# A change to a kernel

A Trainium2 kernel in raw Bass. Each change is traced through the code before it is run; then its result is given, and at the end why.

## The inputs

From the reference program:

~~~python
kernel_name = 'mk_adaln_d1_jaxref_r8_c25e7c'
_drawn_inputs = setup_inputs
def setup_inputs(seed: int=0):
    np.random.seed(seed)
    _w = jnp.asarray
    def _L0_attn_setup():
        import jax, jax.numpy as jnp
        import numpy as np
        import math
        N, S, E, H = (4, 512, 128, 16)
        D = E // H
        key = jax.random.key(seed)
        ks = jax.random.split(key, 9)
        w = 1.0 / math.sqrt(E)
        mk = lambda k, shape: jax.random.normal(k, shape, jnp.float32) * w
        return {'x': jax.random.normal(ks[0], (N, S, E), jnp.float32), 'Wq': mk(ks[1], (E, E)), 'bq': mk(ks[2], (E,)), 'Wk': mk(ks[3], (E, E)), 'bk': mk(ks[4], (E,)), 'Wv': mk(ks[5], (E, E)), 'bv': mk(ks[6], (E,)), 'Wo': mk(ks[7], (E, E)), 'bo': mk(ks[8], (E,))}
    _L0_attn_in = _L0_attn_setup()
    def _L0_ffn_setup():
        import jax, jax.numpy as jnp
        import numpy as np
        B, S, DIM = (4, 256, 128)
        E, K, HID = (8, 2, 512)
        key = jax.random.key(seed)
        ks = jax.random.split(key, 8)
        init = lambda k, sh: jax.random.normal(k, sh, jnp.float32) * 0.02
        return {'x': jax.random.normal(ks[0], (B, S, DIM), jnp.float32), 'gate_w': init(ks[1], (DIM, E)), 'gate_b': jnp.zeros((E,), jnp.float32), 'w1': init(ks[2], (E, DIM, HID)), 'b1': jnp.zeros((E, HID), jnp.float32), 'w2': init(ks[3], (E, HID, DIM)), 'b2': jnp.zeros((E, DIM), jnp.float32), 'ws1': init(ks[4], (DIM, HID)), 'bs1': jnp.zeros((HID,), jnp.float32), 'ws2': init(ks[5], (HID, DIM)), 'bs2': jnp.zeros((DIM,), jnp.float32)}
    _L0_ffn_in = _L0_ffn_setup()
    _L0_c = _w((lambda *s: np.random.randn(*s).astype(np.float32) * 0.05)(8, 128))
    _L0_wmod = _w((lambda *s: np.random.randn(*s).astype(np.float32) * 0.05)(128, 6 * 128) * 128 ** (-0.5))
    _d = {'L0_attn_x': _L0_attn_in['x'], 'L0_attn_Wq': _L0_attn_in['Wq'], 'L0_attn_bq': _L0_attn_in['bq'], 'L0_attn_Wk': _L0_attn_in['Wk'], 'L0_attn_bk': _L0_attn_in['bk'], 'L0_attn_Wv': _L0_attn_in['Wv'], 'L0_attn_bv': _L0_attn_in['bv'], 'L0_attn_Wo': _L0_attn_in['Wo'], 'L0_attn_bo': _L0_attn_in['bo'], 'L0_ffn_gate_w': _L0_ffn_in['gate_w'], 'L0_ffn_gate_b': _L0_ffn_in['gate_b'], 'L0_ffn_w1': _L0_ffn_in['w1'], 'L0_ffn_b1': _L0_ffn_in['b1'], 'L0_ffn_w2': _L0_ffn_in['w2'], 'L0_ffn_b2': _L0_ffn_in['b2'], 'L0_ffn_ws1': _L0_ffn_in['ws1'], 'L0_ffn_bs1': _L0_ffn_in['bs1'], 'L0_ffn_ws2': _L0_ffn_in['ws2'], 'L0_ffn_bs2': _L0_ffn_in['bs2'], 'L0_c': _L0_c, 'L0_wmod': _L0_wmod}
    _x0 = _d['L0_attn_x']
    _d['L0_attn_x'] = jax.random.normal(jax.random.fold_in(jax.random.key(seed), 1), (8, 1024, 128), dtype=_x0.dtype)
    del _x0
    return _d
def setup_inputs(seed=0):
    import zlib
    import numpy as np
    out = dict(_drawn_inputs(seed))
    spreads = {'L0_ffn_gate_b': (0.0, 0.568),
     'L0_ffn_b1': (0.0, 0.8),
     'L0_ffn_b2': (0.0, 0.475),
     'L0_ffn_bs1': (0.0, 0.8),
     'L0_ffn_bs2': (0.0, 0.337)}
    factors = {'L0_attn_bq': 8.0,
     'L0_attn_bk': 7.775,
     'L0_attn_bv': 7.572,
     'L0_ffn_gate_w': 3.375,
     'L0_ffn_w1': 5.98,
     'L0_ffn_w2': 5.471,
     'L0_ffn_ws1': 4.24,
     'L0_ffn_ws2': 3.907}
    for name, (base, spread) in spreads.items():
        noise = np.random.default_rng([zlib.crc32(name.encode()), seed]).standard_normal(out[name].shape)
        drawn = base * np.exp(spread * noise) if base else spread * noise
        out[name] = jnp.asarray(drawn.astype(out[name].dtype))
    for name, factor in factors.items():
        out[name] = (out[name] * factor).astype(out[name].dtype)
    return out
~~~

## The kernel

This version passes the check below. Parts that the changes do not touch are left out, as marked.

~~~python
from contextlib import ExitStack
import concourse.bass as bass
from concourse import mybir
F32, F32R, I32 = mybir.dt.float32, mybir.dt.float32r, mybir.dt.int32
ALU = mybir.AluOpType
ACT = mybir.ActivationFunctionType
AX = mybir.AxisListType
NB, S, E = 8, 1024, 128
P = 128
H, D = 16, 8
HH = H * H
C = S // P
CU = C // 2
SCALE = 1.0 / D ** 0.5
EPS = 1e-5
NX, HID = 8, 512
HC = HID // P
BT = 256
Q = BT // P
GROUPS = (2, 4, 2)
G = len(GROUPS)
FIRST = [sum(GROUPS[:g]) for g in range(G + 1)]
ALL = 2 * NB * S // BT + NX - 1
full_after = lambda batches: (2 * batches * S - NX * (BT - 1)) // BT
begun_after = lambda batches: (2 * batches * S + NX * (BT - 1)) // BT
READY = [full_after(FIRST[g + 1]) for g in range(G - 1)] + [ALL]
ROW = E + 2
SPARE = ALL * BT
def flat(ap):
    return ap.rearrange("p a b -> p (a b)")
def need(engine, semaphore, count):
    if not isinstance(count, int) or count > 0:
        engine.wait_ge(semaphore, count)
def moments(nc, dve, stats, mean, tmp, var, ln_v, base, ready):
    total, gap, squares = tmp
    dve.wait_ge(ln_v, base)
    nc.vector.tensor_tensor(total, stats[:, :, 1], stats[:, :, 4], ALU.add)
    nc.vector.tensor_tensor(gap, stats[:, :, 1], stats[:, :, 4], ALU.subtract)
    nc.vector.tensor_tensor(squares, stats[:, :, 2], stats[:, :, 5], ALU.add).then_inc(ln_v, 1)
    dve.wait_ge(ln_v, base + 1)
    nc.vector.tensor_scalar(mean, total, 0.5, None, ALU.mult)
    nc.vector.scalar_tensor_tensor(gap, gap, 0.25, gap, ALU.mult, ALU.mult)
    nc.vector.tensor_scalar(squares, squares, 1.0 / E, EPS, ALU.mult, ALU.add).then_inc(ln_v, 1)
    dve.wait_ge(ln_v, base + 2)
    nc.vector.tensor_tensor(var, gap, squares, ALU.add).then_inc(ready, 1)
def attend(nc, io, scr, kept, ps):
    with ExitStack() as ctx:
        sb = lambda n, s, d=F32: ctx.enter_context(nc.sbuf_tensor("attend_" + n, s, d))
        sem = lambda n: ctx.enter_context(nc.semaphore("attend_" + n))
        mod, ident, rows, share = (kept[k] for k in ("mod", "ident", "rows", "share"))
        cT, sig, silu = sb("cT", [P, NB]), sb("sig", [P, NB]), sb("silu", [P, NB])
        blanked = sem("slots_blanked")
        wo, bo, wo_in = sb("woT", [P, E]), sb("bo_rows", [P, E]), sem("wo_in")
        modT = sb("modT", [4 * NB, E])
        wmod, raw = sb("wmod", [P, 6, E]), sb("raw_mod", [P, 6, NB])
        sgn, mag = sb("sgn", [P, 2, NB]), sb("mag", [P, 2, NB])
        wqkv, bqkv = sb("w_qkv", [P, 4 * E]), sb("b_qkv", [P, 4 * E])
        b_round, b_rest, b_next = sb("b_round", [P, 4 * E], F32R), sb("b_rest", [P, 4 * E]), sb("b_next", [P, 4 * E], F32R)
        b_parts = sb("b_parts", [P, 4 * E], F32R)
        bog_round, bog_rest, bog_next = (sb(f"bog_{n}", [P, NB * E], d) for n, d in (("round", F32R), ("rest", F32), ("next", F32R)))
        ident_in, kept_in, bog_p, bog_a = sem("ident_in"), sem("kept_in"), sem("bog_p"), sem("bog_a")
        bog, parts = flat(kept["bog"][:, :, :]), kept["bog_parts"]
        x = [sb(f"x{b}", [P, C, E]) for b in range(2)]
        stats, moment, eps = sb("stats", [P, C, 6]), sb("moment", [P, C, 2]), sb("eps", [P, 1])
        std, rstd, offset = (sb(n, [P, C]) for n in ("std", "rstd", "offset"))
        table, table_a = sb("table", [P, 1]), sem("table_a")
        shift = [sb(f"shift{b}", [P, 2, 1]) for b in range(2)]
        hT = sb("hT", [P, S])
        qkv = [sb(f"qkv{b}", [P, C, 3 * E]) for b in range(2)]
        parts_of = lambda c: (0, E, 2 * E) if c % CU == CU - 1 else (E, 2 * E, 0)
        columns_of = lambda c: slice(E, 4 * E) if c % CU == CU - 1 else slice(0, 3 * E)
        QK_RING = CU
        qk_prod = [sb(f"qk_prod{r}", [P, D, H, H]) for r in range(QK_RING)]
        pv_pool = sb("pv_prod_pool", [P, H, H, D])
        DVE_PV = CU - 1
        pv_dve = [sb(f"pv_prod_dve{r}", [P, H, D, H]) for r in range(DVE_PV)]
        top, less = sb("row_max", [P, CU * H]), sb("less_max", [P, CU, HH])
        prob_sb = [sb(f"prob_last{g}", [P, HH]) for g in range(2)]
        total, recip = sb("row_sum", [P, CU * H]), sb("row_recip", [P, CU * H])
        sums = sb("sums", [P, DVE_PV, E])
        out = [sb(f"out{b}", [P, H, C, D]) for b in range(2)]
        wqkv_in, bqkv_in = sem("wqkv_in"), sem("bqkv_in")
        small_in, wmod_in, exp_c, silu_v = sem("small_in"), sem("wmod_in"), sem("exp_neg_c"), sem("silu_v")
        mod_mm, mod_v, mod_tr, modT_v, mod_stored, rows_in = sem("mod_mm"), sem("mod_v"), sem("mod_tr"), sem("modT_v"), sem("mod_stored"), sem("rows_in")
        x_in = [sem(f"x_in{b}") for b in range(2)]
        stats_v, var_ready, std_ready, rstd_v, scale_v, bias_v = (
            sem("stats_v"), sem("var_ready"), sem("std_ready"), sem("rstd_v"), sem("scale_v"), sem("bias_v"))
        xn_ready, xt_mm, hT_done, shift_a = sem("xn_ready"), sem("xt_mm"), sem("hT_done"), sem("shift_a")
        qkv_mm, qkv_copied = sem("qkv_mm"), sem("qkv_copied")
        qk_prod_ready, qk_summed = sem("qk_prod_ready"), sem("qk_summed")
        top_v, less_v, prob_a, total_v, recip_v = (
            sem("row_max_v"), sem("less_max_v"), sem("prob_a"), sem("row_sum_v"), sem("row_recip_v"))
        pv_prod_ready, pv_summed = sem("pv_prod_ready"), sem("pv_summed")
        pv_mult_v, pv_sum_v, norm_v = sem("pv_mult_v"), sem("pv_sum_v"), sem("norm_v")
        stored = [sem(f"out_stored{b}") for b in range(2)]
        score = [ps[:, 2 * g:2 * g + 2, :].rearrange("p a (b s) -> p (a b) s", b=2) for g in range(2)]
        q_acc = [ps[:, 4 + j, 0:3 * E] for j in range(2)]
        t_acc, o_acc = ps[:, 6, :], ps[:, 7, 0:E]
        x_dram = io["x"].rearrange("n (p c) e -> n p c e", c=C)
        o_dram = scr["o"].rearrange("n h (p x) -> n p h x", p=P)
        block = ctx.enter_context(nc.Block())
        def steps(engine, batch):
            for b in range(2):
                batch(b, b)
            with engine.Fori(1, NB // 2 - 1) as i:
                for b in range(2):
                    batch(2 * i + b, b)
            for b in range(2):
                batch(NB - 2 + b, b, more=b == 0)
        @block.sync
        def _(sp):
            sp.dma_start(ident[:, :], io["ident"]).then_inc(ident_in, 16)
            sp.dma_start(cT[:, :], io["cT"]).then_inc(small_in, 16)
            sp.dma_start(wqkv[:, :], io["w_qkv"]).then_inc(wqkv_in, 16)
            sp.dma_start(x[0][:, :, :], x_dram[0]).then_inc(x_in[0], 16)
            sp.dma_start(flat(wmod[:, :, :]), io["wmod"]).then_inc(wmod_in, 16)
            sp.dma_start(bqkv[:, :], io["b_qkv"].partition_broadcast(P)).then_inc(bqkv_in, 16)
            sp.dma_start(x[1][:, :, :], x_dram[1]).then_inc(x_in[1], 16)
            sp.dma_start(bo[:, :], io["bo"].partition_broadcast(P)).then_inc(wo_in, 16)
            sp.dma_start(wo[:, :], io["WoT"]).then_inc(wo_in, 16)
            sp.wait_ge(modT_v, 1)
            for j in range(2):
                sp.dma_start(scr["mod"][j], modT[3 * j * NB:3 * j * NB + NB, :]).then_inc(mod_stored, 16)
            sp.wait_ge(mod_stored, 32)
            sp.dma_start(rows[:, :, :, :].rearrange("p j n e -> p (j n e)"),
                         scr["mod"].rearrange("j n p -> (j n p)").partition_broadcast(P)).then_inc(rows_in, 16)
            for name in ("turn_w", "upper", "token_ids", "ws1", "bs1T", "position"):
                sp.dma_start(kept[name][:, :] if name != "token_ids" else flat(kept[name][:, :, :]), io[name]).then_inc(kept_in, 16)
            for name in ("gate_b", "rank", "block_starts", "experts", "bs2"):
                sp.dma_start(kept[name][:, :], io[name].partition_broadcast(P)).then_inc(kept_in, 16)
            sp.dma_start(kept["ws2"][:, :, :], io["ws2"].rearrange("(c p) d -> p c d", p=P)).then_inc(kept_in, 16)
            sp.dma_start(flat(kept["b1T"][:, :, :]), io["b1T"]).then_inc(kept_in, 16)
            for i in range(8):
                part = slice(i * SPARE // 8, (i + 1) * SPARE // 8)
                sp.dma_start(scr["slots"][part], io["blank"][part]).then_inc(blanked, 16)
            def batch(t, b, more=True):
                if more:
                    sp.wait_ge(xt_mm, 2 * t + 2)
                    sp.dma_start(x[b][:, :, :], x_dram[t + 2]).then_inc(x_in[b], 16)
                sp.wait_ge(norm_v, 2 * t + 2)
                sp.dma_start(o_dram[t], out[b][:, :, :, :].rearrange("p h c d -> p h (c d)")).then_inc(stored[b], 16)
            with sp.Fori(0, NB // 2 - 1) as i:
                for b in range(2):
                    batch(2 * i + b, b)
            for b in range(2):
                sp.wait_ge(stored[b], 16)
            for n in range(2):
                sp.dma_start(kept["xin"][n], x_dram[n]).then_inc(kept_in, 16)
                sp.dma_start(kept["o"][n], scr["o"].rearrange("n h (r c e) -> n (h r) c e", c=C, e=E)[n]).then_inc(kept_in, 16)
            for b in range(2):
                batch(NB - 2 + b, b, more=False)
            sp.wait_ge(kept_in, 16 * (13 + 4))
            for b in range(2):
                sp.wait_ge(stored[b], NB // 2 * 16)
            sp.wait_ge(blanked, 8 * 16)
            sp.wait_ge(rows_in, 16)
        @block.gpsimd
        def _(pool):
            def score_products(t, b, g, js=range(CU)):
                for j in js:
                    c = g * CU + j
                    k = (2 * t + g) * CU + j
                    pool.wait_ge(qkv_copied, t * C + c + 1)
                    need(pool, qk_summed, k - QK_RING + 1)
                    at_q, at_k, _ = parts_of(c)
                    q = qkv[b][:, c, at_q:at_q + E].rearrange("p (d h) -> p d h", d=D)
                    kk = qkv[b][:, c, at_k:at_k + E].rearrange("p (d h) -> p d h", d=D)
                    nc.gpsimd.tensor_tensor(
                        qk_prod[c % QK_RING][:, :, :, :],
                        q.unsqueeze(3).to_broadcast([P, D, H, H]), kk.unsqueeze(2).to_broadcast([P, D, H, H]),
                        ALU.mult).then_inc(qk_prod_ready, 1)
            def value_products(t, b, g):
                v = 2 * t + g
                c = g * CU + CU - 1
                pool.wait_ge(prob_a, 2 * v + 1)
                pool.wait_ge(qkv_copied, t * C + c + 1)
                need(pool, pv_summed, v)
                pr = prob_sb[g][:, :].rearrange("p (q k) -> p k q", q=H)
                at_v = parts_of(c)[2]
                val = qkv[b][:, c, at_v:at_v + E].rearrange("p (k d) -> p k d", k=H)
                nc.gpsimd.tensor_tensor(
                    pv_pool[:, :, :, :],
                    pr.unsqueeze(3).to_broadcast([P, H, H, D]), val.unsqueeze(2).to_broadcast([P, H, H, D]),
                    ALU.mult).then_inc(pv_prod_ready, 1)
            def batch(t, b, more=True):
                score_products(t, b, 1)
                value_products(t, b, 0)
                if more:
                    score_products(t + 1, 1 - b, 0)
                value_products(t, b, 1)
            score_products(0, 0, 0)
            steps(pool, batch)
            pool.wait_ge(rows_in, 16)
            pool.wait_ge(wo_in, 32)
            for dst, source in ((kept["bog"], bo), (kept["wog"], wo)):
                nc.gpsimd.tensor_tensor(dst[:, :, :], rows[:, 0, :, :],
                                        source[:, :].unsqueeze(1).to_broadcast([P, NB, E]), ALU.mult).then_inc(bog_p, 1)
            pool.wait_ge(bog_a, 1)
            nc.gpsimd.tensor_tensor(bog_rest[:, :], bog, bog_round[:, :].bitcast(F32), ALU.subtract).then_inc(bog_p, 1)
            pool.wait_ge(bog_a, 2)
            nc.gpsimd.tensor_tensor(parts[64:96, :], bog_rest[64:96, :], bog_next[64:96, :].bitcast(F32), ALU.subtract)
        @block.scalar
        def _(act):
            act.wait_ge(small_in, 16)
            nc.scalar.activation(sig[:, :], cT[:, :], ACT.Exp, scale=-1.0).then_inc(exp_c, 1)
            def deviation(t):
                act.wait_ge(var_ready, t + 1)
                nc.scalar.activation(std[:, :], moment[:, :, 1], ACT.Sqrt, bias=eps[:, 0:1]).then_inc(std_ready, 1)
            def shifts(t, b):
                nc.scalar.activation(shift[b][:, :, :], mod[:, 0:2, bass.ds(t, 1)], ACT.Identity).then_inc(shift_a, 1)
            def normalise(t, b):
                act.wait_ge(scale_v, t + 1)
                for c in range(C):
                    last = nc.scalar.activation(x[b][:, c, :], x[b][:, c, :], ACT.Identity,
                                                bias=offset[:, c:c + 1], scale=rstd[:, c:c + 1])
                last.then_inc(xn_ready, 1)
            def modulate(t, b):
                for r in range(2):
                    act.wait_ge(xt_mm, 2 * t + r + 1)
                    act.wait_ge(shift_a, t + 1)
                    need(act, qkv_mm, t * C)
                    nc.scalar.activation(hT[:, r * 512:r * 512 + 512], t_acc, ACT.Identity,
                                         bias=shift[b][:, 0, :], scale=shift[b][:, 1, :]).then_inc(hT_done, 1)
            def copy_qkv(t, b, cs):
                for c in cs:
                    need(act, pv_mult_v, DVE_PV * (2 * t - 2))
                    need(act, pv_prod_ready, 2 * t - 2)
                    act.wait_ge(qkv_mm, t * C + c + 1)
                    nc.scalar.activation(qkv[b][:, c, :], q_acc[c % 2], ACT.Identity).then_inc(qkv_copied, 1)
            def probabilities(t, g):
                v = 2 * t + g
                act.wait_ge(less_v, v + 1)
                need(act, pv_prod_ready, v - 1)
                nc.scalar.activation(prob_sb[g][:, :], less[:, CU - 1, :], ACT.Exp, scale=SCALE).then_inc(prob_a, 1)
                nc.scalar.activation(score[g][:, 0:DVE_PV, :], less[:, 0:DVE_PV, :], ACT.Exp,
                                     scale=SCALE).then_inc(prob_a, 1)
# ... lines 237 to 278 left out
        def _(dve):
# ... lines 280 to 289 left out
            def statistics(t, b, full):
                dve.wait_ge(x_in[b], full)
                need(dve, std_ready, t)
                for c in range(C):
                    last = nc.vector.bn_stats(stats[:, c, :], x[b][:, c, :])
                last.then_inc(stats_v, 1)
            def aggregates():
                for c in range(C):
                    last = nc.vector.bn_aggr(moment[:, c, :], stats[:, c, :])
                last.then_inc(var_ready, 1)
            def scales(t, b):
                dve.wait_ge(std_ready, t + 1)
                need(dve, xn_ready, t)
                nc.vector.reciprocal(rstd[:, :], std[:, :]).then_inc(rstd_v, 1)
                dve.wait_ge(rstd_v, t + 1)
                nc.vector.scalar_tensor_tensor(offset[:, :], moment[:, :, 0], -1.0, rstd[:, :],
                                               ALU.mult, ALU.mult).then_inc(scale_v, 1)
            def row_max(t, g):
                v = 2 * t + g
                dve.wait_ge(qk_summed, CU * v + CU)
                rows = score[g].rearrange("p c (q k) -> p (c q) k", q=H)
                nc.vector.tensor_reduce(top[:, :], rows, AX.X, ALU.max).then_inc(top_v, 1)
                dve.wait_ge(top_v, v + 1)
                nc.vector.tensor_tensor(less[:, :, :].rearrange("p c (q k) -> p (c q) k", q=H), rows,
                                        top[:, :].unsqueeze(2).to_broadcast([P, CU * H, H]),
                                        ALU.subtract).then_inc(less_v, 1)
            def row_sum(t, g):
                v = 2 * t + g
                dve.wait_ge(prob_a, 2 * v + 2)
                nc.vector.tensor_reduce(total[:, 0:DVE_PV * H],
                                        score[g][:, 0:DVE_PV, :].rearrange("p c (q k) -> p (c q) k", q=H),
                                        AX.X, ALU.add)
                nc.vector.tensor_reduce(total[:, DVE_PV * H:CU * H],
                                        prob_sb[g][:, :].rearrange("p (q k) -> p q k", q=H),
                                        AX.X, ALU.add).then_inc(total_v, 1)
            def values(t, b, g):
                v = 2 * t + g
                def product(j):
                    c = g * CU + j
                    pr = score[g][:, j, :].rearrange("p (q k) -> p q k", q=H)
                    dve.wait_ge(qkv_copied, t * C + c + 1)
                    at_v = parts_of(c)[2]
                    val = qkv[b][:, c, at_v:at_v + E].rearrange("p (d k) -> p d k", d=D)
                    nc.vector.tensor_tensor(pv_dve[j][:, :, :, :],
                                            pr.unsqueeze(2).to_broadcast([P, H, D, H]),
                                            val.unsqueeze(1).to_broadcast([P, H, D, H]),
                                            ALU.mult).then_inc(pv_mult_v, 1)
                def reduction(j):
                    dve.wait_ge(pv_mult_v, DVE_PV * v + j + 1)
                    nc.vector.tensor_reduce(sums[:, j, :].rearrange("p (q d) -> p q d", q=H), pv_dve[j][:, :, :, :],
                                            AX.X, ALU.add).then_inc(pv_sum_v, 1)
# ... lines 341 to 348 left out
            def divide(t, b, g, full):
                v = 2 * t + g
                need(dve, stored[b], full)
                dve.wait_ge(pv_sum_v, DVE_PV * v + DVE_PV)
                dve.wait_ge(recip_v, v + 1)
                r = recip[:, :].rearrange("p (c q) -> p c q", c=CU).unsqueeze(3).to_broadcast([P, CU, H, D])
                o = out[b][:, :, g * CU:g * CU + CU, :].rearrange("p q c d -> p c q d")
                nc.vector.tensor_tensor(o[:, 0:DVE_PV], sums[:, :, :].rearrange("p c (q d) -> p c q d", q=H),
                                        r[:, 0:DVE_PV], ALU.mult)
                dve.wait_ge(pv_summed, v + 1)
                nc.vector.tensor_tensor(o[:, DVE_PV], o_acc.rearrange("p (q d) -> p q d", q=H), r[:, DVE_PV],
                                        ALU.mult).then_inc(norm_v, 1)
            def batch(t, b, more=True, far=True, i=None):
                i = t // 2 if isinstance(t, int) else i
                row_max(t, 0)
                if isinstance(t, int) and t == 0:
                    pass
                elif b == 1:
                    divide(t - 1, 0, 1, 16 * i)
                else:
                    divide(t - 1, 1, 1, 16 * i - 16)
                row_sum(t, 0)
# ... lines 371 to 413 left out
            aggregates()
            scales(1, 1)
            for b in range(2):
                batch(b, b)
            with dve.Fori(1, NB // 2 - 1) as i:
                for b in range(2):
                    batch(2 * i + b, b, i=i)
            for b in range(2):
                batch(NB - 2 + b, b, more=b == 0, far=False)
            divide(NB - 1, 1, 1, NB // 2 * 16 - 16)
        @block.tensor
        def _(pe):
            pe.wait_ge(wmod_in, 16)
            pe.wait_ge(silu_v, 3)
            for j in range(6):
                last = nc.tensor.matmul(t_acc[:, j * NB:j * NB + NB], wmod[:, j, :], silu[:, :], start=True, stop=True)
            last.then_inc(mod_mm, 1)
            pe.wait_ge(silu_v, 4)
            def turn(t, b):
                for r in range(2):
                    pe.wait_ge(xn_ready, t + 1)
                    need(pe, hT_done, 2 * t + r)
                    for j in range(CU):
                        last = nc.tensor.transpose(t_acc[:, j * P:j * P + P], x[b][:, r * CU + j, :], ident[:, :])
                    last.then_inc(xt_mm, 1)
            def project(t, cs):
                for c in cs:
                    k = t * C + c
                    if c % CU == 0:
                        pe.wait_ge(hT_done, 2 * t + c // CU + 1)
                    need(pe, qkv_copied, k - 1)
                    nc.tensor.matmul(q_acc[c % 2], hT[:, c * P:c * P + P], wqkv[:, columns_of(c)],
                                     start=True, stop=False)
                    nc.tensor.matmul(q_acc[c % 2], share[:, :], b_parts[:, columns_of(c)],
                                     start=False, stop=True).then_inc(qkv_mm, 1)
            def sum_scores(t, b, g, js):
                v = 2 * t + g
                need(pe, pv_mult_v, DVE_PV * (v - 1))
                for j in js:
                    c = g * CU + j
                    pe.wait_ge(qk_prod_ready, CU * v + j + 1)
                    for d in range(D):
                        last = nc.tensor.matmul(score[g][:, j, :], ident[:, :],
                                                flat(qk_prod[c % QK_RING][:, d, :, :]), start=d == 0, stop=d == D - 1)
                    last.then_inc(qk_summed, 1)
            def sum_values(t, g):
                v = 2 * t + g
                pe.wait_ge(pv_prod_ready, v + 1)
                need(pe, norm_v, v)
                for k in range(H):
                    last = nc.tensor.matmul(o_acc, ident[:, :], flat(pv_pool[:, k, :, :]),
                                            start=k == 0, stop=k == H - 1)
                last.then_inc(pv_summed, 1)
            def batch(t, b, more=True):
                if more:
                    turn(t + 1, 1 - b)
                sum_scores(t, b, 1, range(2))
                if more:
                    project(t + 1, range(2))
                sum_scores(t, b, 1, range(2, CU))
                sum_values(t, 0)
                if more:
                    project(t + 1, range(2, CU + 1))
                    for j in range(CU):
                        sum_scores(t + 1, 1 - b, 0, range(j, j + 1))
                        if j != 2:
                            k = CU + 1 + j - (j > 2)
                            project(t + 1, range(k, k + 1))
                sum_values(t, 1)
            pe.wait_ge(mod_v, 6)
            pe.wait_ge(ident_in, 16)
            nc.tensor.transpose(ps[0:4 * NB, 7, 0:E], flat(mod[:, 2:6, :]), ident[:, :]).then_inc(mod_tr, 1)
            turn(0, 0)
            pe.wait_ge(wqkv_in, 16)
            pe.wait_ge(bias_v, 6)
            project(0, range(C))
            sum_scores(0, 0, 0, range(CU))
            steps(pe, batch)
def feed(nc, io, scr, kept, ps):
    STRIPS, SC, W = 2 * NB, C // 2, S // 2
    TH = [n * C for n in GROUPS]
    TM = max(TH)
    group_of = lambda u: sum(u // 2 >= f for f in FIRST[1:G])
    window_of = lambda m: sum(m >= r for r in READY[:G - 1])
    RH = 10
    RX, RW, RU, RY = 6, 5, 3, 4
    with ExitStack() as ctx:
        sb = lambda n, s, d=F32: ctx.enter_context(nc.sbuf_tensor("feed_" + n, s, d))
        sem = lambda n: ctx.enter_context(nc.semaphore("feed_" + n))
        ring = lambda n, s, k, d=F32: [sb(f"{n}{j}", s, d) for j in range(k)]
        sems = lambda n, k: [sem(f"{n}{j}") for j in range(k)]
        mod, rows, share, wog, bog_parts = (kept[k] for k in ("mod", "rows", "share", "wog", "bog_parts"))
        ident, turn_w, gate_b, rank, steps_of, experts_row, position, upper, ids, ws1, ws2, bs1, bs2, b1 = (kept[k] for k in (
            "ident", "turn_w", "gate_b", "rank", "block_starts", "experts", "position", "upper", "token_ids",
            "ws1", "ws2", "bs1T", "bs2", "b1T"))
        o, xin, w_high, w_low, biased = (kept[k] for k in ("o", "xin", "w_high", "w_low", "biased"))
# ... lines 510 to 550 left out
        BETWEEN, AGAIN = 12, (10, 11)
# ... lines 552 to 577 left out
        before, counts = ps[:, 3, 256:256 + NX], ps[:, 3, 272:272 + NX]
# ... lines 579 to 591 left out
        LAG, BACK = 3, 4
        UPS = {}
        END = {2 * FIRST[1] + BACK - 1: (0, 1, 2), 2 * FIRST[2] + BACK - 1: (3, 4, 5, 6), STRIPS + BACK - 1: (7, 8, 9, 10, 11)}
        AFTER = {0: 12, 1: 13, 2: 14, 3: 15}
        EARLY = begun_after(FIRST[G - 1])
        LOAD_AT, STRIDE = EARLY - 1, 2
        sum_after = {LOAD_AT + STRIDE * (u // 2) + u % 2: u for u in range(BETWEEN)}
        by_pool = tuple(range(0, BETWEEN, 2))
        POOL_LAG, DVE_LAG, STORE_LAG = 3, 5, 9
# ... lines 601 to 603 left out
        def load_end(engine, k):
            for j in range(RY):
                engine.wait_ge(y_sent[j], sent_of(j, ALL))
            for u in range(BETWEEN, STRIPS):
                if u in AGAIN:
                    engine.wait_ge(stored[u - AGAIN[0]], 16)
                engine.dma_start(cy[u][k], tokens[k, u // 2, :, chunks(u), :]).then_inc(cy_in[u], 16)
        def store_end(engine, us):
            for u in us:
                engine.wait_ge(end_v, u + 1 - BETWEEN)
                engine.dma_start(out_dram[u // 2, :, chunks(u), :], cy[u][0]).then_inc(end_stored, 16)
# ... lines 615 to 617 left out
        def _(sp):
            def load(n):
                b = n % 2
                sp.wait_ge(o_tr, 2 * n - 2)
                sp.dma_start(o[b], o_dram[n]).then_inc(o_in[b], 16)
                sp.wait_ge(x1_v, 2 * n - 2)
                sp.dma_start(xin[b], x_dram[n]).then_inc(x_in[b], 16)
            def load_w2(m):
                b = m % RW
                if m >= RW:
                    sp.wait_ge(edown_mm, m - RW + 1)
                e = sp.value_load(place_of(m, 0), min_val=0, max_val=NX - 1)
                sp.dma_start(w2[b], io["w2_parts"][bass.ds(e, 1)].rearrange("o p k -> p (o k)")).then_inc(w2_in[b], 16)
            def load_ex(m):
                b = m % RX
                g = window_of(m)
                if m == 0 or m in READY:
                    sp.wait_ge(block_v, g + 1)
                    sp.wait_ge(sent[g], 2 * TH[g] * 16)
                if m >= RX:
                    sp.wait_ge(x_tr, m - RX + 1)
                    sp.wait_ge(y_sent[(m - RX) % RY], 16 * Q * ((m - RX) // RY + 1))
                i = sp.value_load(place_of(m, 1), min_val=0, max_val=ALL - 1)
                sp.dma_start(ex[b][:, :, :], slots[bass.ds(i, 1)].rearrange("o p q e -> p (o q) e")).then_inc(ex_in[b], 16)
            def load_results(u):
                if u == 0:
                    sp.wait_ge(shared_v, STRIPS)
                    for j in range(RY):
                        sp.wait_ge(y_sent[j], sent_of(j, EARLY))
                if u in AGAIN:
                    sp.wait_ge(stored[u - AGAIN[0]], 16)
                for k in range(2):
                    sp.dma_start(cy[u][k], tokens[k, u // 2, :, chunks(u), :]).then_inc(cy_in[u], 16)
            def store(u):
                sp.wait_ge(sum_p, pool_sums(u))
                need(sp, sum_v, dve_sums(u))
                sp.dma_start(out_dram[u // 2, :, chunks(u), :], cy[u][0]).then_inc(stored[min(u, 2)], 16)
            sp.dma_start(flat(b2[:, :, :]), io["b2"].partition_broadcast(P)).then_inc(b2_in, 16)
            for n in range(2, NB):
                load(n)
# ... lines 658 to 684 left out
            sp.wait_ge(end_stored, 16 * (STRIPS - BETWEEN))
        @block.gpsimd
        def _(pool):
            def scatter(h, js):
                for j in js:
                    k, t = j // TH[h], j % TH[h]
                    if j == TH[h]:
                        pool.wait_ge(sent[h], TH[h] * 16)
                        nc.gpsimd.tensor_copy(to(h2_rows[h]), ids[:, 1, FIRST[h] * C:FIRST[h + 1] * C].unsqueeze(2))
                        nc.gpsimd.tensor_copy(h2_rows[h][:, :, E + 1], second_weight[h][:, :]).then_inc(second_p, 1)
                        pool.wait_ge(second_p, h + 1)
                    nc.gpsimd.indirect_dma_start(
                        scr["slots"], bass.IndirectOffsetOnAxis(ap=slot[h][:, k, t:t + 1], axis=0),
                        h2_rows[h][:, t, 0:ROW], None).then_inc(sent[h], 16)
            def gate_ws2(n):
                if n >= 6:
                    pool.wait_ge(down_mm, 2 * (n - 6) + 2)
                nc.gpsimd.tensor_tensor(ws2_of(n), ws2[:, :, :], rows[:, 1, n:n + 1, :].to_broadcast([P, HC, E]),
                                        ALU.mult).then_inc(gated_p, 1)
            def results(m):
                b = m % RY
                pool.wait_ge(y_v, m + 1)
                for q in range(Q):
                    nc.gpsimd.indirect_dma_start(
                        scr["results"], bass.IndirectOffsetOnAxis(ap=to(ex[m % RX])[:, q, :], axis=0),
                        y[b][:, q, :], None).then_inc(y_sent[b], 16)
            def sum_up(u):
                n, both = u // 2, cy[u][0]
                pool.wait_ge(cy_in[u], 32)
                nc.gpsimd.tensor_tensor(both, both, cy[u][1], ALU.add).then_inc(both_p, 1)
                pool.wait_ge(both_p, pool_sums(u))
                nc.gpsimd.tensor_tensor(both, both, rows[:, 1, n:n + 1, :].to_broadcast([P, SC, E]), ALU.mult).then_inc(cgated_p, 1)
                pool.wait_ge(cgated_p, pool_sums(u))
                nc.gpsimd.tensor_tensor(both, both, x1[:, n, chunks(u), :], ALU.add).then_inc(sum_p, 1)
            for n in range(6):
                gate_ws2(n)
            pool.wait_ge(slot_v, 1)
            scatter(0, range(2 * TH[0]))
            pool.wait_ge(slot_v, 2)
            scatter(1, range(TH[1]))
            for n in range(6, NB):
                gate_ws2(n)
            scatter(1, range(TH[1], 2 * TH[1]))
            pool.wait_ge(slot_v, 3)
            upto_2 = lambda m: min(2 * TH[2], EACH_2 * min(m, SOON) + 3 * max(0, m - READY[0]) // 4)
            for m in range(ALL):
# ... lines 731 to 738 left out
        def _(pe):
            def turn_o(u):
                b = (u // 2) % 2
                if u >= 4:
                    pe.wait_ge(o_in[b], 16 * (u // 4))
                need(pe, attn_a, u)
                for j in range(SC):
                    last = nc.tensor.transpose(o_acc[:, j * P:j * P + P], o[b][:, (u % 2) * SC + j, :], ident[:, :])
                last.then_inc(o_tr, 1)
            def project(u):
                n = u // 2
                pe.wait_ge(attn_a, u + 1)
                need(pe, x1_v, u)
                for j in range(SC):
                    nc.tensor.matmul(p_acc[:, j * P:j * P + P], attn[u % 2][:, j * P:j * P + P], wog[:, n, :],
                                     start=True, stop=False)
                    last = nc.tensor.matmul(p_acc[:, j * P:j * P + P], share[:, :], bog_parts[:, n * E:n * E + E],
                                            start=False, stop=True)
                last.then_inc(proj_mm, 1)
            def turn_xn(u):
                pe.wait_ge(xn_a, u + 1)
                need(pe, h2_a, u)
                for j in range(SC):
                    last = nc.tensor.transpose(t_acc[:, j * P:j * P + P], xn[(u // 2) % 2][:, (u % 2) * SC + j, :], ident[:, :])
                last.then_inc(xn_tr, 1)
            def turn_back(u):
                pe.wait_ge(h2_a, u + 1)
                need(pe, rows_v, u)
                need(pe, count_v, group_of(u))
                for j in range(SC):
                    last = nc.tensor.matmul(back[j], h2T[u % RH][:, j * P:j * P + P], turn_w[:, :], start=True, stop=True)
                last.then_inc(back_mm, 1)
            def count_up(h):
                pe.wait_ge(total_v, h + 1)
                nc.tensor.matmul(before, upper[:, :], total[:, :], start=True, stop=True)
                nc.tensor.matmul(counts, ones[:, :], total[:, :], start=True, stop=True).then_inc(count_mm, 1)
            def shared_ups(u):
                for j in range(HC):
                    need(pe, gelu_a, u * HC + j - 1)
                    nc.tensor.matmul(up[j % 2], ws1[:, j * P:j * P + P], h2T[u % RH][:, :],
                                     start=True, stop=True).then_inc(up_mm, 1)
            def shared_downs(u):
                need(pe, shared_v, u)
                pe.wait_ge(gated_p, u // 2 + 1)
                pe.wait_ge(gelu_a, u * HC + HC)
                for q in range(SC):
                    for j in range(HC):
                        last = nc.tensor.matmul(down[:, q * E:q * E + E], hid[u % 2][:, j, q * P:q * P + P],
                                                ws2_of(u // 2)[:, j, :], start=j == 0, stop=j == HC - 1)
                last.then_inc(down_mm, 1)
            def turn_ex(m):
                b = m % RX
                need(pe, x_low_v, m)
                pe.wait_ge(ex_in[b], 16 * (m // RX) + 16)
                for q in range(Q):
                    last = nc.tensor.transpose(ex_tr[:, q * P:q * P + P], ex[b][:, q, 0:E], ident[:, :])
                last.then_inc(x_tr, 1)
            def expert_ups(m):
                b = m % RU
                pe.wait_ge(w_low_v, m + 1)
                pe.wait_ge(x_low_v, m + 1)
                for j in range(HC):
                    acc, cols = eup[j], slice(j * P, j * P + P)
                    if j % 2 == 0:
                        need(pe, egelu_a, (m - 1) * HC + j + 2)
                    nc.tensor.matmul(acc, w_high[b][:, cols], x_high[b], start=True, stop=False)
                    nc.tensor.matmul(acc, w_high[b][:, cols], x_low[b], start=False, stop=False)
                    nc.tensor.matmul(acc, w_low[b][:, cols], x_high[b],
                                     start=False, stop=True).then_inc(eup_mm, 1)
            def expert_downs(m):
                need(pe, ebiased_v, m - 1)
                pe.wait_ge(w2_in[m % RW], 16 * (m // RW) + 16)
                pe.wait_ge(egelu_a, m * HC + HC)
                for q in range(Q):
                    for j in range(HC):
                        last = nc.tensor.matmul(edown[m % 2][:, q * E:q * E + E], ehid[m % 2][:, j, q * P:q * P + P],
                                                w2[m % RW][:, j * E:j * E + E], start=j == 0, stop=j == HC - 1)
                last.then_inc(edown_mm, 1)
            def sum_both(u):
                pe.wait_ge(cy_in[u], 32)
                need(pe, end_gated_v, u - BETWEEN - 2)
                for k in range(2):
                    last = nc.tensor.matmul(both_acc[u % 3], ident[:, :], cy[u][k].rearrange("p c e -> p (c e)"),
                                            start=k == 0, stop=k == 1)
                last.then_inc(both_mm, 1)
# ... lines 824 to 867 left out
            def keep_o(u):
                act.wait_ge(o_tr, u + 1)
                need(act, proj_mm, u - 1)
                nc.scalar.activation(attn[u % 2], o_acc, ACT.Identity).then_inc(attn_a, 1)
            def modulate(u):
                n = u // 2
                act.wait_ge(xn_tr, u + 1)
                if u >= RH:
                    act.wait_ge(up_mm, (u - RH + 1) * HC)
                    act.wait_ge(back_mm, u - RH + 1)
                nc.scalar.activation(h2T[u % RH][:, :], t_acc, ACT.Identity, bias=mod[:, 3, n:n + 1],
                                     scale=mod[:, 4, n:n + 1]).then_inc(h2_a, 1)
            def deviation(n):
                act.wait_ge(moment_v, n + 1)
                nc.scalar.activation(std[:, :], moment[:, :, 1], ACT.Sqrt, bias=eps[:, 0:1]).then_inc(std_a, 1)
            def normalise(n):
                act.wait_ge(offset_v, n + 1)
                need(act, xn_tr, 2 * n - 2)
                for c in range(C):
                    last = nc.scalar.activation(xn[n % 2][:, c, :], x1[:, n, c, :], ACT.Identity,
                                                bias=offset[:, c:c + 1], scale=rstd[:, c:c + 1])
                    if c % SC == SC - 1:
                        last.then_inc(xn_a, 1)
            def gelus(u):
                need(act, down_mm, u - 1)
                for j in range(HC):
                    act.wait_ge(up_mm, u * HC + j + 1)
                    nc.scalar.activation(hid[u % 2][:, j, :], up[j % 2], ACT.Gelu, bias=bs1[:, j:j + 1]).then_inc(gelu_a, 1)
            def weights(h):
                act.wait_ge(gap_v, h + 1)
                nc.scalar.activation(gap[:, 0:TH[h]], gap[:, 0:TH[h]], ACT.Exp).then_inc(exp_a, 1)
            def expert_of(m):
                if m == 0 or m in READY:
                    act.wait_ge(block_v, window_of(m) + 1)
                return nc.scalar.value_load(place_of(m, 0), min_val=0, max_val=NX - 1)
            def split(m, e):
                b = m % RU
                need(act, eup_mm, (m - RU + 1) * HC)
                nc.scalar.activation(w_high[b][:, :], w1[:, bass.ds(e, 1), :].rearrange("p o k -> p (o k)"),
                                     ACT.Copy).then_inc(w_high_a, 1)
            def expert_gelus(m, e):
                need(act, edown_mm, m - 1)
                for j in range(HC):
                    act.wait_ge(eup_mm, m * HC + j // 2 * 2 + 2)
                    nc.scalar.activation(ehid[m % 2][:, j, :], eup[j], ACT.Gelu,
                                         bias=b1[:, bass.ds(e, 1), j]).then_inc(egelu_a, 1)
# ... lines 914 to 951 left out
        def _(dve):
            done = [0]
            def step(instruction):
                done[0] += 1
                instruction.then_inc(v, 1)
                dve.wait_ge(v, done[0])
            tt, ts = nc.vector.tensor_tensor, nc.vector.tensor_scalar
            def join(u):
                n, b = u // 2, (u // 2) % 2
                if u >= 4:
                    dve.wait_ge(x_in[b], 16 * (u // 4))
                dve.wait_ge(proj_mm, u + 1)
                tt(x1[:, n, chunks(u), :], three(p_acc, SC), xin[b][:, chunks(u), :], ALU.add).then_inc(x1_v, 1)
                dve.wait_ge(x1_v, u + 1)
                for j in range(SC):
                    c = (u % 2) * SC + j
                    last = nc.vector.bn_stats(stats[:, c, :], x1[:, n, c, :])
                last.then_inc(stats_v, 1)
            def aggregate(n):
                need(dve, std_a, n)
                dve.wait_ge(stats_v, 2 * n + 2)
                for c in range(C):
                    last = nc.vector.bn_aggr(moment[:, c, :], stats[:, c, :])
                last.then_inc(moment_v, 1)
            def scales(n):
                dve.wait_ge(std_a, n + 1)
                need(dve, xn_a, 2 * n)
                nc.vector.reciprocal(rstd[:, :], std[:, :]).then_inc(rstd_v, 1)
                dve.wait_ge(rstd_v, n + 1)
                nc.vector.scalar_tensor_tensor(offset[:, :], moment[:, :, 0], -1.0, rstd[:, :],
                                               ALU.mult, ALU.mult).then_inc(offset_v, 1)
            def keep_rows(u):
                g = group_of(u)
                here, t = h2_rows[g], (u - 2 * FIRST[g]) * SC
                beside = ps[:, 7, 0:(SC - 1) * (E + NX)].rearrange("p (c e) -> p c e", c=SC - 1)
                if u == 2 * FIRST[G - 1]:
                    dve.wait_ge(sent[0], 2 * TH[0] * 16)
                dve.wait_ge(back_mm, u + 1)
                nc.vector.tensor_copy(here[:, t:t + SC - 1, :], beside)
                nc.vector.tensor_copy(here[:, t + SC - 1, :], back[SC - 1]).then_inc(rows_v, 1)
            def add(u):
                here = x1[:, u // 2, chunks(u), :]
                dve.wait_ge(down_mm, u + 1)
                dve.wait_ge(xn_a, u + 1)
                tt(here, here, three(down, SC), ALU.add).then_inc(shared_v, 1)
            def choose(g):
                T = TH[g]
# ... lines 999 to 1014 left out
            def number(g):
                T = TH[g]
# ... lines 1017 to 1032 left out
            def summed(ap):
                step(nc.vector.tensor_tensor_scan(ends[:, :], ones[:, 0:NX], ap, 0.0, ALU.mult, ALU.add))
                return ends
            def place(g, earlier):
# ... lines 1037 to 1041 left out
                if g == 0:
                    step(nc.vector.tensor_copy(rows_n[g][:, :], counts))
                else:
                    step(tt(rows_n[g][:, :], counts, rows_n[g - 1][:, :], ALU.add))
                step(tt(over[:, :, :], rows_n[g][:, :].unsqueeze(2).to_broadcast([P, NX, blocks]),
                        steps_of[:, :].unsqueeze(1).to_broadcast([P, NX, blocks]), ALU.is_gt))
                step(nc.vector.tensor_reduce(begun[g][:, :], over[:, :, :], AX.X, ALU.add))
                fresh = begun[0] if g == 0 else small[1]
                if g:
                    step(tt(fresh[:, :], begun[g][:, :], begun[g - 1][:, :], ALU.subtract))
# ... lines 1052 to 1057 left out
                if g == 0:
# ... lines 1059 to 1061 left out
                    step(tt(ranks, ranks, all_t(offset_of[:, :]), ALU.add))
                else:
                    seen, room, jump = small[3], small[4], small[5]
                    tt(seen[:, :], rows_n[g - 1][:, :], before, ALU.add).then_inc(count_v, 1)
# ... lines 1066 to 1093 left out
            def list_blocks(g):
# ... lines 1095 to 1101 left out
                if g == 0:
                    many = full[0]
                else:
                    many = small[3]
                    now_full = full[g] if g < G - 1 else begun[g - 1]
                    step(tt(many[:, :], now_full[:, :], full[g - 1][:, :], ALU.subtract))
                until = summed(many[:, :])
# ... lines 1109 to 1115 left out
                if g == G - 1:
                    step(tt(value[:, :], last_b[g - 1][:, :], here, ALU.subtract))
                else:
                    step(tt(value[:, :], new_b[g][:, :], lo[g][:, :], ALU.subtract))
                    if g:
# ... lines 1121 to 1130 left out
                step(nc.vector.tensor_reduce(was[:, 0:1], value[:, :], AX.X, ALU.add))
                step(tt(block_f[:, :], position[:, :] if g == 0 else block_f[:, :], was[:, 0:1], ALU.add))
                step(tt(hot[:, :], hot[:, :], experts_row[:, :], ALU.mult))
                if g == G - 1:
                    step(tt(value[:, :], here, new_end[g][:, :], ALU.is_ge))
                    step(tt(hot[:, :], hot[:, :], value[:, :], ALU.add))
                if g == 0:
                    step(nc.vector.tensor_reduce(expert_f[:, :], hot[:, :], AX.X, ALU.add))
                else:
                    step(nc.vector.tensor_reduce(was[:, 0:1], hot[:, :], AX.X, ALU.add))
                    step(tt(expert_f[:, :], expert_f[:, :], was[:, 0:1], ALU.add))
# ... lines 1142 to 1145 left out
            def rest_of_w(m):
                b = m % RU
                if m == 0 or m in READY:
                    dve.wait_ge(block_v, window_of(m) + 1)
                e = nc.vector.value_load(place_of(m, 0), min_val=0, max_val=NX - 1)
                need(dve, eup_mm, (m - RU + 1) * HC)
                dve.wait_ge(w_high_a, m + 1)
                tt(w_low[b][:, :], w1[:, bass.ds(e, 1), :].rearrange("p o k -> p (o k)"), w_high[b][:, :].bitcast(F32),
                   ALU.subtract).then_inc(w_low_v, 1)
                return e
            def split_x(m):
                b = m % RU
                need(dve, eup_mm, (m - RU + 1) * HC)
                dve.wait_ge(x_tr, m + 1)
                nc.vector.tensor_copy(x_high[b], ex_tr).then_inc(x_high_v, 1)
                dve.wait_ge(x_high_v, m + 1)
                tt(x_low[b], ex_tr, x_high[b].bitcast(F32), ALU.subtract).then_inc(x_low_v, 1)
            def finish(m, e):
                b = m % RY
                dve.wait_ge(edown_mm, m + 1)
                tt(biased[b][:, :, :], three(edown[m % 2], Q), b2[:, bass.ds(e, 1), :].to_broadcast([P, Q, E]),
                   ALU.add).then_inc(ebiased_v, 1)
                need(dve, y_sent[b], 16 * Q * (m // RY))
                dve.wait_ge(ebiased_v, m + 1)
                tt(y[b], biased[b][:, :, :], weight_of(ex[m % RX]).to_broadcast([P, Q, E]), ALU.mult).then_inc(y_v, 1)
            def sum_up(u, steps=range(3)):
                n, both = u // 2, cy[u][0]
                if 0 in steps:
                    dve.wait_ge(cy_in[u], 32)
                    tt(both, both, cy[u][1], ALU.add).then_inc(both_v, 1)
                if 1 in steps:
                    dve.wait_ge(both_v, dve_sums(u))
                    tt(both, both, rows[:, 1, n:n + 1, :].to_broadcast([P, SC, E]), ALU.mult).then_inc(cgated_v, 1)
                if 2 in steps:
                    dve.wait_ge(cgated_v, dve_sums(u))
                    tt(both, both, x1[:, n, chunks(u), :], ALU.add).then_inc(sum_v, 1)
            def end_sum(u):
                n, here = u // 2, cy[u][0]
                dve.wait_ge(both_mm, u + 1 - BETWEEN)
                tt(here, three(both_acc[u % 3], SC), rows[:, 1, n:n + 1, :].to_broadcast([P, SC, E]),
                   ALU.mult).then_inc(end_gated_v, 1)
                dve.wait_ge(end_gated_v, u + 1 - BETWEEN)
                tt(here, here, x1[:, n, chunks(u), :], ALU.add).then_inc(end_v, 1)
# ... lines 1189 to 1241 left out
def block_kernel(nc, io, out):
    io = dict(io, out=out)
    T = NB * C
    with ExitStack() as ctx:
        sb = lambda n, s, d=F32: ctx.enter_context(nc.sbuf_tensor(n, s, d))
        ps = ctx.enter_context(nc.psum_tensor("ps", [P, 8, 512], F32))
        kept = {
            "mod": sb("mod", [P, 6, NB]), "ident": sb("ident", [P, P]), "rows": sb("mod_rows", [P, 2, NB, E]),
            "bog": sb("bo_gated", [P, NB, E]), "wog": sb("wo_gated", [P, NB, E]),
            "bog_parts": sb("bog_parts", [P, NB * E], F32R), "share": sb("share", [P, P], F32R),
# ... lines 1252 to 1257 left out
        with ExitStack() as early:
            merged = early.enter_context(nc.sbuf_tensor("merged", [P, 4, C, E], F32))
# ... lines 1260 to 1262 left out
        scr = {
            "mod": nc.dram_tensor("mod_scratch", [2, NB, E], F32).ap(),
            "o": nc.dram_tensor("o_scratch", [NB, H, S * D], F32).ap(),
            "slots": nc.dram_tensor("slots_scratch", [ALL * BT, ROW], F32).ap(),
            "results": nc.dram_tensor("results_scratch", [SPARE + 2 * NB * S, E], F32).ap(),
# ... lines 1268 to 1270 left out
def kernel(**inputs):
# ... lines 1272 to 1280 left out
    arrays = {
        "x": a["attn_x"], "cT": a["c"].T, "wmod": a["wmod"], "ident": np.eye(P, dtype=f32),
        "w_qkv": np.concatenate([a["attn_Wv"].T[:, order], a["attn_Wq"].T[:, order], a["attn_Wk"].T[:, order],
                                 a["attn_Wv"].T], 1),
# ... lines 1285 to 1299 left out
    io = {k: nc.dram_tensor(f"in_{k}", v.shape, mybir.dt.from_np(v.dtype), kind="ExternalInput").ap()
          for k, v in arrays.items()}
    out = nc.dram_tensor("out", (NB, S, E), F32, kind="ExternalOutput").ap()
# ... lines 1303 to 1306 left out
~~~

## The check

Each version is built for the chip and then run in the instruction-level simulator with its race detector on. The run must end, and the outputs must be finite and agree with the reference within bounds. A version can fail by a data race, a semaphore race, a deadlock, NaN or inf, wrong values, a read of memory that it has not written, or a refusal by the build. The simulator fills memory that was never written with NaN and refuses most reads of bytes that still belong to an earlier tile.

## Change 1, to the kernel above

~~~diff
--- before.py
+++ after.py
@@ -88,6 +88,9 @@
         xn_ready, xt_mm, hT_done, shift_a = sem("xn_ready"), sem("xt_mm"), sem("hT_done"), sem("shift_a")
         qkv_mm, qkv_copied = sem("qkv_mm"), sem("qkv_copied")
         qk_prod_ready, qk_summed = sem("qk_prod_ready"), sem("qk_summed")
+        FOLDED = (0,)
+        fold_mark = sb("fold_mark", [P, 1])
+        folded = [sem(f"qk_folded{j}") for j in FOLDED]
         top_v, less_v, prob_a, total_v, recip_v = (
             sem("row_max_v"), sem("less_max_v"), sem("prob_a"), sem("row_sum_v"), sem("row_recip_v"))
         pv_prod_ready, pv_summed = sem("pv_prod_ready"), sem("pv_summed")
@@ -169,6 +172,12 @@
                         qk_prod[c % QK_RING][:, :, :, :],
                         q.unsqueeze(3).to_broadcast([P, D, H, H]), kk.unsqueeze(2).to_broadcast([P, D, H, H]),
                         ALU.mult).then_inc(qk_prod_ready, 1)
+                    if j in FOLDED:
+                        half = qk_prod[c % QK_RING]
+                        pool.wait_ge(qk_prod_ready, k + 1)
+                        nc.gpsimd.tensor_tensor(fold_mark[:, :], ident[:, 0:1], ident[:, 0:1], ALU.mult)
+                        pool.dma_start(half[:, 0:D // 2, :, :], half[:, D // 2:D, :, :],
+                                       accum_op=ALU.add).then_inc(folded[FOLDED.index(j)], 16)
             def value_products(t, b, g):
                 v = 2 * t + g
                 c = g * CU + CU - 1
@@ -188,6 +197,7 @@
                 if more:
                     score_products(t + 1, 1 - b, 0)
                 value_products(t, b, 1)
+            pool.wait_ge(ident_in, 16)
             score_products(0, 0, 0)
             steps(pool, batch)
             pool.wait_ge(rows_in, 16)
@@ -451,10 +461,15 @@
                 need(pe, pv_mult_v, DVE_PV * (v - 1))
                 for j in js:
                     c = g * CU + j
-                    pe.wait_ge(qk_prod_ready, CU * v + j + 1)
-                    for d in range(D):
+                    terms = D
+                    if j in FOLDED:
+                        terms = D // 2
+                        pe.wait_ge(folded[FOLDED.index(j)], 16 * v + 16)
+                    else:
+                        pe.wait_ge(qk_prod_ready, CU * v + j + 1)
+                    for d in range(terms):
                         last = nc.tensor.matmul(score[g][:, j, :], ident[:, :],
-                                                flat(qk_prod[c % QK_RING][:, d, :, :]), start=d == 0, stop=d == D - 1)
+                                                flat(qk_prod[c % QK_RING][:, d, :, :]), start=d == 0, stop=d == terms - 1)
                     last.then_inc(qk_summed, 1)
             def sum_values(t, g):
                 v = 2 * t + g
~~~

### Trace

1. The hunks, in order.
   - Hunk 1 adds `FOLDED = (0,)`, an SBUF tensor `fold_mark` [128, 1] fp32 and one semaphore, `qk_folded0`.
   - Hunk 2, in Pool `score_products`, acts for j = 0 only. It waits on `qk_prod_ready`, writes `fold_mark` from `ident`, and issues an accumulating DMA of `half[:, 4:8]` onto `half[:, 0:4]`, with +16 on `folded[0]`.
   - Hunk 3 makes Pool wait for `ident_in` before its first product.
   - Hunk 4, in PE `sum_scores`, acts for j = 0. It uses 4 matmuls instead of 8, waits on `folded[0]` at 16v + 16 in place of `qk_prod_ready`, and sets `stop` at `terms - 1`.

2. Names and space. `fold_mark` holds 4 bytes of data per partition, plus any padding. The kept tensors are partly left out, so no total can be formed, and the growth is tiny. One more semaphore joins the several dozen of `attend`. The printed names come nowhere near 256, and `folded` is created before the block that uses it.

3. Legality of the DMA. `qk_prod[r]` is [P, D, H, H] = [128, 8, 16, 16] fp32, 8192 bytes per partition. The source `half[:, 4:8]` is bytes 4096..8191 and the destination `half[:, 0:4]` is bytes 0..4095. Both are [128, 4, 16, 16], contiguous and disjoint, with partitions on dim 0 only. The Trainium skill, in its DMA page, allows accumulation during a DMA only on the software path issued from GpSimd, and `pool.dma_start` is that path. There is no cast. Each destination element is named once, and a row holds 1024 elements. This closes for shape and engine.

4. Legality of the Pool instruction. `nc.gpsimd.tensor_tensor(fold_mark, ident[:, 0:1], ident[:, 0:1], ALU.mult)` has all operands in SBUF, [128, 1] fp32. `ident` is written by SP's first DMA with `.then_inc(ident_in, 16)`, and the new `pool.wait_ge(ident_in, 16)` stands before `score_products(0, 0, 0)`. The bytes have therefore landed. PE also waits on `ident_in` at 16. The semaphore has one increment and is never cleared, so two waiters do no harm.

5. Does the DMA read products that Pool has not finished? For v = 0, k = 0: the product increments `qk_prod_ready` to 1, and `pool.wait_ge(qk_prod_ready, k + 1)` waits for 1. For t = 3, g = 1, j = 0: v = 7, k = 28, wait 29, and products 0..28 make 29. For t = 7, g = 1: k = 60, wait 61. Every product before k has counted once and none after it is issued yet. The value needs exactly product k, so all eight Q7 cores' writes are covered. The `fold_mark` instruction between wait and DMA touches neither operand.

6. Does PE read before the addition lands? PE waits `folded[0]` at 16v + 16. At v = 0 that is 16; at v = 7 it is 128; at v = 15 it is 256. One DMA per (t, g) adds 16, so the v-th DMA ends at 16(v + 1), matching the full increment. The old wait for `qk_prod_ready` is gone for j = 0, but the DMA itself was issued behind that count, so slices 0..3 are complete through it. For j = 1..3 the old wait stays, at 4v + 2..4v + 4.

7. Can two fold DMAs be in flight on one semaphore, so that a partial count from each meets the wait? The DMA page warns of exactly this. DMA v + 1 follows product k = 4(v + 1), which is preceded by `need(pool, qk_summed, k - QK_RING + 1)` = 4v + 1. That count is reached only after PE finishes j = 0 of v, which began after `folded[0]` reached 16v + 16. At v = 0 the next product needs `qk_summed` 1; at v = 14 it needs 57. So DMA v has fully landed before DMA v + 1 is issued, and the shared semaphore is unambiguous.

8. Is slot 0 overwritten while it is still read? c = 4g + j, so j = 0 always maps to slot `c % 4` = 0. The next writer of slot 0 is product k + 4, guarded by the same `qk_summed` count. It comes after the four PE reads, and those come after the DMA's reads of 4:8 and writes of 0:4. The products for j = 1..3 go to slots 1..3, untouched by the DMA still in flight.

9. `fold_mark` is rewritten 16 times and read by nobody. Are two writes unordered? Between the writes of v and v + 1 Pool issues products j = 1, 2, 3 and the next j = 0, and the second write stands behind the wait for that last one's count. The operand also covers the same partitions each time, so each Q7 core serves its own bytes, in its own order as the GPSIMD page describes. No stale read can arise.

10. Can it hang? Pool's new waits are on its own already issued product and on SP's first DMA, which needs nothing. PE's new wait needs a DMA issued right behind product j = 0, whose prerequisites are the same as before: `qkv_copied` and an older `qk_summed`. In PE's `batch`, `sum_scores(t + 1, 1 - b, 0, ...)` precedes `sum_values(t, 1)`. Pool issues the matching products before `value_products(t, b, 1)`, so the order agrees as before. Completion of the DMA needs no later Pool instruction. No cycle appears.

11. Values. After the DMA, slice d holds P[d] + P[d + 4] for d = 0..3. Four identity matmuls with `start` at d = 0 and `stop` at d = 3 sum all eight terms. `last.then_inc(qk_summed, 1)` still fires once per j, so `row_max`'s 4v + 4 is unchanged. The first matmul's bank flag behaves as before, since the j groups in one bank run one after another. Only the fp32 addition order changes. Slices 4..7 stay unread afterwards.

12. Loop trips. Pool and PE both use `steps`: t = 0, 1, then 2i + b for i = 1..2, then 6, 7. The final `more=False` skips t + 1 = 8 on both sides, so there are 16 folds and 16 waits. The last DMA is awaited by PE at 256, so none is left in flight when the qk buffers are released.

13. Weighing. No fault was found. The riskiest new access is the in-place accumulating DMA over slot 0 with one shared semaphore. It closes on `need(pool, qk_summed, k - QK_RING + 1)` together with PE's wait for 16v + 16. What remains is the builder's treatment of the accumulating SBUF-to-SBUF DMA and the unseen space total. The forecast is a pass.

Verdict before the run: it passes the check (chance of passing: 82 in 100).

### Result

The version passed the check. It also gave the right result on a Trainium2 chip.

## Why change 1 passed

A near version failed with a data race:

~~~text
RaceCondition: Single-core race (core 0)
WRITE(attend_qk_prod0) without proper synchronization with prior op READ(attend_qk_prod0) which is Pool instruction #7, but this WRITE is only synchronized with Pool instructions through #6. The current op is SDMA packets on SWDGE queue 0 (qPoolDynamic) engines 0,1,2,3,4,5,6,7,8,9,10,11,12,13,14,15 (#0 on engine 0).
Prior Instruction I-154 :  PL TensorTensor wait:S[attend_qk_prod_ready]>=1 out=[dt.float32@attend_fold_mark_set:[[1, 128], [1, 1]]] in=[dt.float32@attend_qk_prod0_set:[[2048, 128], [1, 1]], dt.float32@attend_qk_prod0_set:[[2048, 128], [1, 1]]] op=AluOpType.mult 
[cut]
~~~

From that version to this one:

~~~diff
--- before.py
+++ after.py
@@ -176,5 +176,5 @@
                         half = qk_prod[c % QK_RING]
                         pool.wait_ge(qk_prod_ready, k + 1)
-                        nc.gpsimd.tensor_tensor(fold_mark[:, :], half[:, 0, 0, 0:1], half[:, 0, 0, 0:1], ALU.mult)
+                        nc.gpsimd.tensor_tensor(fold_mark[:, :], ident[:, 0:1], ident[:, 0:1], ALU.mult)
                         pool.dma_start(half[:, 0:D // 2, :, :], half[:, D // 2:D, :, :],
                                        accum_op=ALU.add).then_inc(folded[FOLDED.index(j)], 16)
@@ -198,4 +198,5 @@
                     score_products(t + 1, 1 - b, 0)
                 value_products(t, b, 1)
+            pool.wait_ge(ident_in, 16)
             score_products(0, 0, 0)
             steps(pool, batch)
~~~

The riskiest place is the accumulating DMA that writes `half[:, 0:D // 2, :, :]` in place. `pool.wait_ge(qk_prod_ready, k + 1)` covers the product, but it does not cover the marker instruction issued after that wait, which increments nothing. The marker is harmless only because it reads `ident[:, 0:1]` and writes `fold_mark`, neither of which the DMA touches.

The near version's marker read `half[:, 0, 0, 0:1]`, which is element 0 of the DMA's destination. The message names exactly that pair: the read is Pool instruction #7, I-154, while the DMA's write is synchronized "only ... through #6". The rule comes from the message: a wait on an earlier product does not order a DMA behind a later, unsignalled Pool read. The Trainium skill's GPSIMD page agrees that consecutive Pool instructions are no barrier between the Q7 cores. Whether the near version harms a chip was not run.

The new operand needs its own producer ordered, which `pool.wait_ge(ident_in, 16)` does before the first product. PE's `16 * v + 16` wait covers the landing. `need(pool, qk_summed, k - QK_RING + 1)` keeps one fold in flight: product 4 needs count 1, which PE gives only after fold 0 has landed. The shared semaphore is therefore never filled by two DMAs.

The trace in hindsight. The forecast was right. Step 5 decided it: the wait for `k + 1` covers the product, and the marker "touches neither operand" of the DMA, which is precisely what the near version broke. Step 4 closed the new `ident` read, and step 7 closed the partial-count hazard with 1 for the second fold and 57 for the last. The counts 16, 128 and 256 also recompute. Step 13 left open the builder's treatment of the accumulating SBUF-to-SBUF DMA and the space total; the passing run settles both for this version, and the chip run gave the right result.

To carry over. When a DMA is added that overwrites a buffer in place, check every instruction issued between the one whose increment the last semaphore wait counts and the DMA for a read or write of that buffer, since the wait does not cover what its engine issued after the counted instruction. If such an instruction is pointed at another operand, check that operand's producer is waited for.
